# A change to a kernel

A Trainium2 kernel in raw Bass. Each change is traced through the code before it is run; then its result is given, and at the end why.

## The inputs

From the reference program:

~~~python
kernel_name = 'mk_gps_d2_gnn_r16_280b8b'
~~~

The reference program's inputs, by name, type and shape:

~~~text
x: float32 [3125, 256]
src: int32 [50000]
dst: int32 [50000]
edge_type_8: int32 [50000]
L0_gnn_W: float32 [8, 256, 256]
L0_gnn_attn_src: float32 [8, 32]
L0_gnn_attn_dst: float32 [8, 32]
L0_mix_W_qkv: float32 [256, 384]
L0_mix_W_out: float32 [128, 256]
L0_mix_b_out: float32 [256]
L0_ffn_Wr: float32 [256, 8]
L0_ffn_W1s: float32 [256, 1024]
L0_ffn_b1s: float32 [1024]
L0_ffn_W2s: float32 [1024, 256]
L0_ffn_b2s: float32 [256]
L0_ffn_W1p: float32 [8, 256, 1024]
L0_ffn_b1p: float32 [8, 1024]
L0_ffn_W2p: float32 [8, 1024, 256]
L0_ffn_b2p: float32 [8, 256]
L1_gnn_W1: float32 [256, 256]
L1_gnn_b1: float32 [256]
L1_gnn_W2: float32 [256, 256]
L1_gnn_att_src: float32 [256]
L1_gnn_att_dst: float32 [256]
L1_gnn_b2: float32 [256]
L1_mix_w_qkv: float32 [256, 768]
L1_mix_b_qkv: float32 [768]
L1_mix_norm_g: float32 [256]
L1_mix_norm_b: float32 [256]
L1_mix_w_fc1: float32 [256, 768]
L1_mix_b_fc1: float32 [768]
L1_mix_w_fc2: float32 [768, 256]
L1_mix_b_fc2: float32 [256]
L1_ffn_attention_mask: float32 [8, 1, 1, 256]
L1_ffn_wr: float32 [256, 1]
L1_ffn_br: float32 [1]
L1_ffn_w1: float32 [256, 1024]
L1_ffn_b1: float32 [1024]
L1_ffn_w2: float32 [1024, 256]
L1_ffn_b2: float32 [256]
~~~

## The kernel

This version passes the check below. Parts that the changes do not touch are left out, as marked.

~~~python
import itertools
from contextlib import ExitStack, contextmanager
import concourse.bass as bass
from concourse import mybir
ALU = mybir.AluOpType
ACT = mybir.ActivationFunctionType
AX = mybir.AxisListType
F32 = mybir.dt.float32
I32 = mybir.dt.int32
BF16 = mybir.dt.bfloat16
P = 128
N = 3125
D = 256
DC = D // P
NT = (N + P - 1) // P
NP = NT * P
# ... lines 17 to 21 left out
CH = 16
# ... lines 23 to 25 left out
def before(u, slots, unroll=U):
# ... lines 27 to 30 left out
def earlier(i, u, slots, unroll=U):
# ... lines 32 to 45 left out
def stage(nc, *names):
    here = next(STAGES)
    sems = [nc.alloc_semaphore(f"{n}_{here}") for n in names]
# ... lines 49 to 66 left out
    def sb(self, name, shape, dt=F32):
        return self.ctx.enter_context(self.nc.sbuf_tensor(name, shape, dt))
# ... lines 69 to 73 left out
        self.mean2, self.mean, self.gap, self.gap2, self.m2, self.var, self.sd, self.r0, self.r1, self.r2, self.r3, self.rs = (
            m.sb(tag + n, [P, NT]) for n in ("mean2", "mean", "gap", "gap2", "m2", "var", "sd", "r0", "r1", "r2", "r3", "rs"))
    def variance(self, dve, link, lo, many, made):
        of = slice(lo, lo + many)
        st = self.st[:, of, :]
        mean2, mean, gap, gap2, m2, var = (v[:, of] for v in (self.mean2, self.mean, self.gap, self.gap2, self.m2, self.var))
# ... lines 80 to 87 left out
        of = slice(lo, lo + many)
        var, r0, r1, r2, r3, rs = (v[:, of] for v in (self.var, self.r0, self.r1, self.r2, self.r3, self.rs))
# ... lines 90 to 98 left out
        def _(pool):
            pool.iota(c.iota[:], [[1, P]], 0, 0, allow_small_or_imprecise_dtypes=True)
            pool.iota(part[:], [[0, 1]], 0, 1, allow_small_or_imprecise_dtypes=True)
            pool.iota(c.head[:], [[P, DC], [-D0, H0]], 0, 1, allow_small_or_imprecise_dtypes=True)
            pool.iota(c.token[:], [[P, NT]], 0, 1, allow_small_or_imprecise_dtypes=True).then_inc(iotas, 1)
        @block.sync
        def _(sp):
            full = (NT - 1) * P
            sp.dma_start(x[:, 0:NT - 1, :], x_in[0:full].rearrange("(t p) d -> p t d", p=P)).then_inc(x_loaded, 16)
            sp.wait_ge(x_zeroed, 1)
            sp.dma_start(x[0:TAIL, NT - 1, :], x_in[full:N]).then_inc(x_loaded, 16)
            sp.wait_ge(x_loaded, 32)
# ... lines 111 to 128 left out
        self.iota = m.sb("iota", [P, P])
# ... lines 130 to 132 left out
        self.token = m.sb("token", [P, NT])
# ... lines 134 to 138 left out
def layer_norm(nc, tag, c, x, xnt, xn=None, gain=None, bias=None):
# ... lines 140 to 143 left out
        mean2, mean, gap, gap2, m2, var, vareps, sd, r0, r1, r2, r3, rs = (
            m.sb(tag + n, [P, NT]) for n in ("mean2", "mean", "gap", "gap2", "m2", "var", "vareps", "sd", "r0", "r1", "r2", "r3", "rs"))
# ... lines 146 to 228 left out
        def _(sp):
            sp.dma_start(w[:], a["L0_gnn_W"].rearrange("r o f -> (r o) f").rearrange("(q p) f -> p q f", p=P)).then_inc(w_loaded, 16)
            for s, n in enumerate(("attn_src", "attn_dst")):
                sp.dma_start(av[:, s, :], a["L0_gnn_" + n].rearrange("h d -> (h d)").rearrange("(k p) -> p k", p=P),
                             allow_slow_non_contiguous=True).then_inc(av_loaded, 16)
            sp.dma_start(cat[:, :, CK:CS], a["L0_mix_W_qkv"].rearrange("(k p) j -> p k j", p=P)[:, :, P:3 * P]).then_inc(kv_loaded, 16)
            sp.wait_ge(kv_loaded, 16)
        @block.vector
        def _(dve):
            dve.wait_ge(av_loaded, 32)
            for k in range(DC):
                for s in range(2):
                    dve.tensor_scalar(heads[:, k, s, :], c.head32[:, k, :], av[:, s, k:k + 1], None,
                                      ALU.mult).then_inc(blocked, 1)
# ... lines 243 to 276 left out
HALF = G // 2
# ... lines 278 to 281 left out
CHUNKS = [(lo, min(CH, G - lo)) for lo in range(0, G, CH)]
# ... lines 283 to 286 left out
        self.step = m.sb("e_step", [BH, 2, BLK])
        self.back = m.sb("e_back", [BH, 2, BLK])
        self.first = m.sb("e_first", [BH, 2, BLK])
        self.last = m.sb("e_last", [BH, 2, BLK])
# ... lines 291 to 299 left out
        self.same = m.sb("e_same", [1, G])
# ... lines 301 to 319 left out
        def _(dve):
            dve.memset(raw[:, 1, 1, :], FAR)
            dve.memset(raw[:, 0, 1, :], 0)
            dve.memset(raw[:, 2, 1, :], 0).then_inc(zeroed, 1)
# ... lines 324 to 329 left out
        def _(sp):
            sp.wait_ge(packed_up, 1)
            for h in range(2):
                sp.dma_start(packed[h * BH:(h + 1) * BH], pk[:, h, :]).then_inc(stored, 16)
            sp.wait_ge(stored, 32)
# ... lines 335 to 352 left out
        def _(pe):
            pe.matmul(total[:, 0:NT + 1], c.ones[0:BH, :], cnt[:], start=True, stop=True).then_inc(totalled, 1)
            for q, src in enumerate((rawf[:, 0], vrow)):
                for h in range(2):
                    for k in range(K2):
                        last = pe.transpose(turn[:, q, (h * K2 + k) * P:(h * K2 + k) * P + BH],
                                            src[:, h, k * P:(k + 1) * P], c.ident[0:BH, 0:BH])
                last.then_inc(block_turned, 1)
        @block.scalar
        def _(act):
            for q, dst in enumerate((e.block_src, e.block_row)):
                act.wait_ge(block_turned, q + 1)
                act.copy(dst[:].rearrange("p k (h b) -> p k h b", h=2),
                         turn[:, q, :].rearrange("p (h k b) -> p k h b", h=2, k=K2)[:, :, :, 0:BH]).then_inc(block_kept, 1)
# ... lines 367 to 400 left out
        row = m.sb("g_row", [P, 2], I32)
        below = m.sb("g_below", [P, 2, NB])
        got = m.sb("g_got", [HALF, 2, BLK], I32)
# ... lines 404 to 411 left out
        same = m.sb("g_same", [H0, NB])
        prev = m.sb("g_prev", [H0, NB])
        this = m.sb("g_this", [H0, NB])
        step = m.sb("g_step", [HALF, 2, BLK + 1])
# ... lines 416 to 422 left out
        def _(sp):
            sp.wait_ge(low_made, 1)
            for h in range(2):
                sp.dma_start(low_row[h * BH:(h + 1) * BH], low[:, h, :]).then_inc(rows_out, 16)
            sp.wait_ge(local_cast, 1)
            for h in range(2):
                sp.dma_start(local_row[h * HALF:(h + 1) * HALF], cast[:, h, :]).then_inc(rows_out, 16)
            sp.wait_ge(rows_out, 64)
# ... lines 431 to 588 left out
PARTS = 3
def several(nc, engine, row, lo, many, top, waited=False):
# ... lines 591 to 602 left out
VW = H0 * HW
# ... lines 604 to 616 left out
        landed, stored = (landed0, landed1, landed2), (stored0, stored1, stored2)
# ... lines 618 to 621 left out
        of = m.sb("p_of", [P, 2, K2, U, H0 * R0])
# ... lines 623 to 633 left out
        mo = m.sb("p_mo", [P, D])
        ring = m.ps("p_ring", [P, 4, 512])
# ... lines 636 to 646 left out
        def _(pool):
            pool.wait_ge(preset, 1)
            for v in range(UNITS):
                if v >= 2:
                    pool.wait_ge(picked, v - 1)
                pool.tensor_tensor(of[:, v % 2], rid[:].rearrange("p h r -> p (h r)").unsqueeze(1).unsqueeze(1).broadcast_to([P, K2, U, H0 * R0]),
                                   e.rel[:, :, v * U:(v + 1) * U].unsqueeze(3).broadcast_to([P, K2, U, H0 * R0]), ALU.subtract).then_inc(masked, 1)
        @block.sync
        def _(sp):
            sp.dma_start(wq[:], a["L0_mix_W_qkv"].rearrange("(k p) j -> p k j", p=P)[:, :, 0:P]).then_inc(loaded, 16)
            sp.dma_start(wo[:], a["L0_mix_W_out"]).then_inc(loaded, 16)
            units = local_row.rearrange("(b g) e -> b (g e)", g=U)
            for v in range(UNITS):
                if v >= NV:
                    sp.wait_ge(hot, v - NV + 1)
                sp.dma_start(brow[:, v % NV, :], units[v:v + 1].broadcast_to([P, BT * P])).then_inc(landed[v % NV], 16)
# ... lines 663 to 795 left out
        self.block, self.multiplied, self.kept = names
        self.xnt, self.w, self.mask, self.ring = xnt, w, mask, ring
        self.keys, self.vals, self.sc_src, self.sc = keys, vals, sc_src, sc
    def tiles(self, lo, hi):
        multiplied, kept, ring = self.multiplied, self.kept, self.ring
        @self.block.tensor
        def _(pe):
            for t in range(lo, hi):
                if t >= 2:
                    pe.wait_ge(kept, t - 1)
                for k in range(DC):
                    last = pe.matmul(ring[:, t % 2, 0:WIDE], self.xnt[:, k, t * P:(t + 1) * P], self.w[:, k, :], start=(k == 0), stop=(k == DC - 1))
                last.then_inc(multiplied, 1)
        @self.block.scalar
        def _(act):
            for t in range(lo, hi):
                act.wait_ge(multiplied, t + 1)
                act.activation(self.keys[:, t, :], ring[:, t % 2, 0:P], ACT.Identity, bias=self.mask[:, t:t + 1])
                act.copy(self.vals[:, t, :], ring[:, t % 2, P:2 * P])
                act.copy(self.sc_src[:, t, :], ring[:, t % 2, 2 * P:2 * P + R0 * H0])
                act.copy(self.sc[:, t, :], ring[:, t % 2, 2 * P + R0 * H0:WIDE]).then_inc(kept, 1)
# ... lines 817 to 832 left out
    step = 2
    steps = [(h, q) for h in range(2) for q in range(0, channels, step)]
    first = [(h, q, min(step, heads - q)) for h in range(2) for q in range(0, heads, step)]
    per = len(first) // 2
# ... lines 837 to 881 left out
        def _(act):
            for h in range(2):
                act.wait_ge(shifted, h + 1)
                act.activation(s[:, h], s[:, h], ACT.Exp, scale=-1.0).then_inc(exped, 1)
            for n, (h, q) in enumerate(steps):
                act.wait_ge(back_turned, n + 1)
                src = turn[:, n % 2, :].rearrange("p (j k g) -> p k g j", j=step, k=K2)
                act.copy(out[:, :, h * BH:(h + 1) * BH, q:q + step], src[:, :, 0:BH, :]).then_inc(back_kept, 1)
# ... lines 890 to 965 left out
        def _(pool):
            for b in range(NB):
                if b >= slots:
                    pool.wait_ge(freed, b - slots + 1)
                for k in range(K2):
                    pool.indirect_dma_start(rows[:, b % slots, k, :], None, table,
                                            bass.IndirectOffsetOnAxis(index[:, k, b:b + 1], 0)).then_inc(gathered[b % slots], 16)
        @block.sync
        def _(sp):
            for b in range(NB):
                sp.wait_ge(gathered[b % slots], 16 * K2 * (b // slots + 1))
                sp.sem_inc(ready, 1)
                if LAG <= b < NB - slots + LAG:
                    pairs = sp.value_load(e.upto[0:1, b - LAG:b - LAG + 1], min_val=1, max_val=G)
                    sp.wait_ge(weighted, pairs)
                    sp.sem_inc(freed, 1)
# ... lines 982 to 1055 left out
        self.xnt, self.x, self.act_func, self.weights = xnt, x, act_func, weights
        self.fb = weights[2].shape[1]
        steps = []
        for lo in range(0, NT, 2):
# ... lines 1060 to 1062 left out
        for i, step in enumerate(steps):
            self.due[6 + i * (G - 12) // len(steps)].append(step)
    def place(self, m, sems, up_ps):
        self.up, self.shaped, self.down, self.biased, self.added = sems
# ... lines 1067 to 1069 left out
        w1, b1, w2, b2 = self.weights
        for lo, many, f, t in self.due[n]:
# ... lines 1072 to 1090 left out
        w1, b1, w2, b2 = self.weights
        for lo, many, f, t in self.due[n]:
# ... lines 1093 to 1100 left out
        w1, b1, w2, b2 = self.weights
        for lo, many, f, t in self.due[n - 2] if n >= 2 else ():
# ... lines 1103 to 1110 left out
RING, FREE = 28, CH + LEAD
def attend(nc, c, e, xnt, x_in, dst, one, g, bo, table, acc):
# ... lines 1113 to 1115 left out
    first = {lo: pc for pc, (lo, m) in enumerate(CHUNKS)}
    step_of = {lo - LEAD + i: (pc, lo, m, i) for pc, (lo, m) in enumerate(CHUNKS) for i in range(LEAD + 1)}
    with Mem(nc) as m_, stage(nc, "cleared", "ready", "freed", "apart", "hot", "weighted", "multiplied", "summed",
# ... lines 1119 to 1155 left out
        def _(pool):
            for b in range(NB):
                if b >= RING:
                    pool.wait_ge(freed, b - RING + 1)
                for k in range(K2):
                    pool.indirect_dma_start(rows[:, b % RING, k, :], None, table,
                                            bass.IndirectOffsetOnAxis(e.block_row[:, k, b:b + 1], 0)).then_inc(gathered[b % RING], 16)
        @block.sync
        def _(sp):
            for b in range(NB):
                sp.wait_ge(gathered[b % RING], 16 * K2 * (b // RING + 1))
                sp.sem_inc(ready, 1)
                if FREE <= b < NB - RING + FREE:
                    pairs = sp.value_load(e.upto[0:1, b - FREE:b - FREE + 1], min_val=1, max_val=G)
                    sp.wait_ge(weighted, pairs)
                    sp.sem_inc(freed, 1)
# ... lines 1172 to 1300 left out
        def _(dve):
# ... lines 1302 to 1371 left out
            def weigh(n, b):
# ... lines 1373 to 1377 left out
                row = rows[:, bass.ds(b % RING, 1), :, 0:VW].squeeze(1)
# ... lines 1379 to 1397 left out
            blks, tiles = [], []
            for n in range(-LEAD, G + 2):
# ... lines 1400 to 1419 left out
                if n >= 2:
                    if (n - 2) % U == 0:
                        tiles = several(nc, mybir.EngineType.DVE, e.tile, n - 2, U, NT)
# ... lines 1423 to 1426 left out
        def _(pool):
            for t in tensors:
                pool.memset(t, 0.0)
NX = 8
TOP_BIG = 1.0e6
GM = 256
NS = NX
NBIG = 2 * N // GM
NG = NBIG + NS
NSLOT = NBIG * GM + NS * P
HALVES = NSLOT // P
assert (2 * N + NX * (P - 1)) // P <= HALVES and GM == 2 * P and NBIG == 3 * NS and NSLOT % (8 * P) == 0
def route_and_share(nc, c, acc, degree, xnt, x, xn, router, weights, loads, best, slots, expert, rows):
    w1, b1, w2, b2 = weights
# ... lines 1441 to 1447 left out
    half = chunk // 2
    with Mem(nc) as m, stage(nc, "router_loaded", "loaded", "divided", "joined", "stats", "varied", "preset", "rooted", "normed", "turned", "kept",
# ... lines 1450 to 1456 left out
        mo = Moments(m, "r_")
# ... lines 1458 to 1464 left out
        same = m.sb("r_same", [P, NT, NX])
        place = m.sb("r_place", [P, NT, NX])
        first = m.sb("r_first", [P, NT])
# ... lines 1468 to 1480 left out
        row = m.sb("pl_row", [P, 2, NT])
        spare = m.sb("pl_spare", [P, 2, NT])
# ... lines 1483 to 1492 left out
        def _(sp):
            sp.dma_start(wr[:], router, allow_slow_non_contiguous=True).then_inc(router_loaded, 16)
            for dst, of in loads:
                sp.dma_start(dst, of, allow_slow_non_contiguous=True).then_inc(loaded, 16)
# ... lines 1497 to 1546 left out
        def _(act):
# ... lines 1548 to 1561 left out
            for j in range(NT // U):
                for f in range(fb):
                    v = j * fb + f
                    act.wait_ge(up, v + 1)
                    if j and f == 0:
                        act.wait_ge(down, j * U)
                    act.activation(hid[:, f, :].rearrange("p (n t) -> p n t", n=2), up_ps[:, f % 2, :, 0:half],
                                   ACT.Gelu, bias=b1[:, f:f + 1]).then_inc(shaped, 1)
# ... lines 1570 to 1573 left out
        def _(pool):
            pool.memset(minus_half[:], -0.5).then_inc(preset, 1)
            pool.wait_ge(preset, 1)
            for g in range(NT // U):
# ... lines 1578 to 1584 stand in the diff
            done = [0]
            def link(ins):
                done[0] += 1
# ... lines 1588 to 1591 left out
            def add(t):
                dve.tensor_tensor(x[:, t, :], x[:, t, :], b2[:], ALU.add).then_inc(biased, 1)
                dve.wait_ge(biased, t + 1)
                dve.wait_ge(down, t + 1)
                dve.tensor_tensor(x[:, t, :], x[:, t, :], down_ps[:, t % 2, 0:D], ALU.add).then_inc(added, 1)
            def prepare(g):
                of = slice(g * U, (g + 1) * U)
                v = heads[:, of, :, 0:D0]
                dve.tensor_tensor(v, v, den[:, of, :].unsqueeze(3).broadcast_to([P, U, H0, D0]), ALU.mult).then_inc(divided, 1)
# ... lines 1601 to 1607 left out
                for t in range(g * U, (g + 1) * U):
                    dve.bn_stats(mo.st[:, t, :], x[:, t, :]).then_inc(stats, 1)
                dve.wait_ge(stats, (g + 1) * U)
                mo.variance(dve, link, g * U, U, varied)
# ... lines 1612 to 1618 stand in the diff
            link(dve.tensor_scalar(den[:], heads[:, :, :, D0], 1e-12, None, ALU.add))
            link(dve.reciprocal(den[:], den[:]))
            for g in range(3):
# ... lines 1622 to 1638 left out
            dve.tensor_tensor(logits[:], logits[:], wide(top[:]), ALU.subtract).then_inc(lowered, 1)
# ... lines 1640 to 1688 left out
                link(dve.tensor_tensor(mine[:, n], one[:, n], pos[:].rearrange("p e t -> p t e"), ALU.mult))
            link(dve.tensor_reduce(row[:], mine[:], AX.X, ALU.add))
            for n in range(2):
# ... lines 1692 to 1697 stand in the diff
                dve.memset(index[:, NBIG + j:NBIG + j + 2], float(NBIG + j // 2))
            link(dve.tensor_scalar(back[:], c.iota[:, 0:NX], -1.0, float(NS - 1), ALU.mult, ALU.add))
            link(dve.tensor_tensor(less[:], cum_pairs[:].unsqueeze(1).broadcast_to([P, NG, NX]),
# ... lines 1701 to 1705 left out
            dve.tensor_scalar(beyond[:], gid[:, NBIG:NG], float(NX), None, ALU.is_ge)
            link(dve.tensor_tensor(odd_gid[:], odd_gid[:], gid[:, NBIG:NG], ALU.subtract))
            link(dve.tensor_tensor(odd_gid[:], odd_gid[:], beyond[:], ALU.mult))
            link(dve.tensor_tensor(gid[:, NBIG:NG], gid[:, NBIG:NG], odd_gid[:], ALU.add))
            dve.tensor_scalar(expert[:], gid[:], float(NX - 1), None, ALU.min)
            for t in range(PLACED + 1, NT):
# ... lines 1712 to 1726 stand in the diff
            pool.indirect_dma_start(rows, bass.IndirectOffsetOnAxis(slots[:, n, t:t + 1], 0), xn[:, t, :], None).then_inc(scattered, 16)
    pool.wait_ge(scattered, 16 * 2 * NT)
# ... lines 1729 to 1748 stand in the diff
        turn = m.ps("x_turn", [P, DC, GM])
        up_ps = m.ps("x_up", [P, 3, 512])
        down_ps = m.ps("x_down", [P, 2, 512])
        @block.sync
        def _(sp):
            def load_first(i, v):
                b, at, lo, many = v % 2, *where(i, v)
                e = sp.value_load(expert[0:1, bass.ds(at, 1)], min_val=0, max_val=NX - 1)
# ... lines 1757 to 1789 stand in the diff
                b, many = v % 2, gt[v]
                pe.wait_ge(have_rows[b], (i * 2 + v // 2 + 1) * 16)
                pe.wait_ge(kept, i * 4 + v + 1)
                for k in range(DC):
                    for j in range(many):
                        last = pe.transpose(turn[:, k, j * P:(j + 1) * P], xr[:, b, j, k * P:(k + 1) * P], c.ident[:])
                last.then_inc(turned, 1)
            def body(i, more):
                for v in range(4):
# ... lines 1799 to 1801 left out
                    for f in range(fb):
                        pe.wait_ge(shaped, g * fb + f + 1 - before(f, 3, fb) + CREDIT)
# ... lines 1804 to 1806 left out
                        last.then_inc(up, 1)
# ... lines 1808 to 1811 left out
                    pe.wait_ge(shaped, (g + 1) * fb + CREDIT)
                    pe.wait_ge(second[b], (i * 2 + v // 2 + 1) * 32)
                    for j in range(gt[v]):
                        pe.wait_ge(out_made[1 - b], i * 2 + v // 2 + 1)
                        for f in range(fb):
                            last = pe.matmul(down_ps[:, j, 0:D], hid[:, f, j * P:(j + 1) * P], w2[:, b, f, :], start=(f == 0), stop=(f == fb - 1))
                        last.then_inc(down, 1)
# ... lines 1819 to 1823 left out
        def _(act):
# ... lines 1825 to 1828 left out
            def body(i, more):
                for v in range(4):
                    b, width = v % 2, gt[v] * P
                    for f in range(fb):
                        act.wait_ge(up, (i * 4 + v) * fb + f + 1)
                        act.activation(hid[:, f, 0:width], up_ps[:, f % 3, 0:width], ACT.Gelu, bias=b1[:, b, f:f + 1]).then_inc(shaped, 1)
# ... lines 1835 to 1838 left out
            act.sem_inc(kept, 1)
            act.sem_inc(shaped, CREDIT)
            keep_rows(0, 0)
            with act.Fori(0, NS - 1) as i:
                body(i, True)
            body(NS - 1, False)
# ... lines 1845 to 1859 stand in the diff
            block, loaded, cleared, chain, rooted, added, stats, varied, deviated, normed, turned, kept, multiplied, scaled, stored, *got):
        y = m.sb("je_y", [P, depth, 2, D])
        mo = Moments(m, "je_")
# ... lines 1863 to 1879 stand in the diff
            sp.wait_ge(stored, 16 * (NT // U))
        @block.vector
        def _(dve):
# ... lines 1883 to 1887 left out
            def normalise(lo):
# ... lines 1889 to 1893 left out
                for t in range(lo, lo + U):
                    dve.tensor_scalar(xn[:, t, :], x[:, t, :], mo.mean[:, t:t + 1], mo.rs[:, t:t + 1],
                                      ALU.subtract, ALU.mult).then_inc(normed, 1)
            dve.memset(h1[:, NT, :], 0.0).then_inc(cleared, 1)
            link(dve.tensor_scalar(deg[:], degree[:], 1.0, None, ALU.add))
            dve.wait_ge(rooted, 1)
            link(dve.reciprocal(r0[:], root[:]))
            link(dve.tensor_tensor(r1[:], r0[:], r0[:], ALU.mult))
            link(dve.tensor_tensor(r2[:], r1[:], deg[:], ALU.mult))
# ... lines 1903 to 1909 stand in the diff
                    dve.scalar_tensor_tensor(out=x[:, t, :], in0=y[:, t % depth, n, :], scalar=best[:, n, t:t + 1],
                                             in1=x[:, t, :], op0=ALU.mult, op1=ALU.add).then_inc(added, 1)
                dve.wait_ge(added, 2 * t + 2)
                dve.bn_stats(mo.st[:, t, :], x[:, t, :]).then_inc(stats, 1)
# ... lines 1914 to 1936 left out
        def _(act):
            def scale(t):
                act.wait_ge(multiplied, t + 1)
                act.activation(h1[:, t, :], prod[:, t % 3, 0:D], ACT.Identity, scale=dinv[:, t:t + 1]).then_inc(scaled, 1)
# ... lines 1941 to 1955 left out
    t1 = m.sb(tag + "w1", [P, DC, hidden])
# ... lines 1957 to 1966 left out
def mlp(nc, tag, c, xnt, x, act_func, weights, ride=None):
    w1, b1, w2, b2 = weights
    fb = w2.shape[1]
    chunk = U * P
    half = chunk // 2
# ... lines 1972 to 1976 left out
        up_ps = m.ps(tag + "up", [P, 2, 2, 512])
        down_ps = m.ps(tag + "down", [P, 2, 512])
# ... lines 1979 to 1996 left out
        def _(act):
            act.sem_inc(shaped, CREDIT)
            with act.Fori(0, NT // U) as j:
                for f in range(fb):
                    act.wait_ge(up, j * fb + f + 1)
                    act.activation(hid[:, f, :].rearrange("p (n t) -> p n t", n=2), up_ps[:, f % 2, :, 0:half],
                                   act_func, bias=b1[:, f:f + 1]).then_inc(shaped, 1)
# ... lines 2004 to 2021 left out
        def _(sp):
            for dst, src in pairs:
                sp.dma_start(dst, src, allow_slow_non_contiguous=True).then_inc(loaded, 16)
            sp.wait_ge(loaded, 16 * len(pairs))
# ... lines 2026 to 2030 left out
def score2(nc, c, e, att_target, own, local_row, low_row, s, source, banks, room):
# ... lines 2032 to 2037 left out
    with Mem(nc) as m, stage(nc, "hot", "low_hot", "matched", "low_matched", "scored", "masked", "picked", "low_scored", "high_made",
# ... lines 2039 to 2041 left out
        row, low = loads[0:3], loads[3:6]
# ... lines 2043 to 2067 left out
        def _(pe):
            for v in range(units):
# ... lines 2070 to 2078 left out
                if v < UNITS:
                    at = several(nc, mybir.EngineType.PE, e.tile, v * U, U, NT)
# ... lines 2081 to 2103 left out
        def _(act):
            for q in range(2):
                act.wait_ge(red_turned, q + 1)
                act.copy(red[:, q], turn[0:HALF, q, :].rearrange("p (h e) -> p h e", h=2)).then_inc(red_kept, 1)
            for q in range(2):
                act.wait_ge(chosen, q + 1)
                act.copy(s[:, :, q, :], pick[0:BH, q, :].rearrange("p (h e) -> p h e", h=2)).then_inc(s_kept, 1)
# ... lines 2111 to 2150 left out
        def _(sp):
            sp.dma_start(w2e[:, :, 0:D], w2.rearrange("(k p) d -> p k d", p=P)).then_inc(loaded, 16)
            for s, v in enumerate((att_src, att_dst)):
                sp.dma_start(att[:, s, :], row_of(v).broadcast_to([P, D])).then_inc(loaded, 16)
        @block.vector
        def _(dve):
            dve.wait_ge(loaded, 48)
            for s in range(2):
                dve.tensor_tensor(tmp[s][:], w2e[:, :, 0:D], att[:, s, :].unsqueeze(1).broadcast_to([P, DC, D]), ALU.mult).then_inc(multiplied, 1)
            for s in range(2):
                dve.wait_ge(multiplied, s + 1)
                dve.tensor_reduce(w2e[:, :, D + s], tmp[s][:], AX.X, ALU.add)
# ... lines 2163 to 2217 left out
        def _(act):
            for t in range(NT):
                act.wait_ge(turned, t + 1)
                if t >= 3:
                    act.wait_ge(multiplied, t - 2)
                act.activation(ht[:, t % 3, :], turn[:, t % 2, 0:D], ACT.Relu).then_inc(relued, 1)
        @block.sync
        def _(sp):
            for lo in range(0, NT, U):
                sp.wait_ge(kept, lo + U)
                sp.dma_start(table[lo * P:(lo + U) * P].rearrange("(t p) d -> p t d", p=P), out[:, lo:lo + U, 0:D]).then_inc(stored, 16)
            sp.wait_ge(stored, 16 * (NT // U))
H1, D1 = 4, 64
def convolve_and_mix(nc, c, e, xnt, wqkv, bkv, bq, table, acc, x, gain, shift, wqt, g):
# ... lines 2232 to 2242 left out
    with Mem(nc) as m, stage(nc, "ready", "freed", "apart", "hot", "multiplied", "summed", "kv_made", "kv_kept", "in_context",
# ... lines 2244 to 2252 left out
        mean2, mean, gap, gap2, m2, var, vareps, sd, r0, r1, r2, r3, rs = (
            m.sb("cm_" + n, [P, NT]) for n in ("mean2", "mean", "gap", "gap2", "m2", "var", "vareps", "sd", "r0", "r1", "r2", "r3", "rs"))
# ... lines 2255 to 2268 left out
        ring = m.ps("cm_ring", [P, 2, 512])
# ... lines 2270 to 2273 left out
        def _(pool):
            for b in range(NB):
                if b >= SLOTS:
                    pool.wait_ge(freed, b - SLOTS + 1)
                for k in range(K2):
                    pool.indirect_dma_start(rows[:, b % SLOTS, k, :], None, table,
                                            bass.IndirectOffsetOnAxis(e.block_src[:, k, b:b + 1], 0)).then_inc(gathered[b % SLOTS], 16)
        @block.sync
        def _(sp):
            for b in range(NB):
                sp.wait_ge(gathered[b % SLOTS], 16 * K2 * (b // SLOTS + 1))
                sp.sem_inc(ready, 1)
                if LAG <= b < NB - SLOTS + LAG:
                    pairs = sp.value_load(e.upto[0:1, b - LAG:b - LAG + 1], min_val=1, max_val=G)
                    sp.wait_ge(multiplied, pairs)
                    sp.sem_inc(freed, 1)
# ... lines 2290 to 2393 left out
        def _(dve):
# ... lines 2395 to 2400 left out
            for n in range(G):
# ... lines 2402 to 2466 left out
                if n % U == 0:
                    tiles = several(nc, mybir.EngineType.DVE, e.tile, n, U, NT)
# ... lines 2469 to 2474 left out
def finish(nc, c, acc, table, degree, bias, x, xnt, router, mlp_in, w, cnt, gate):
    fb = 8
    half = U * P // 2
# ... lines 2478 to 2488 left out
    with Mem(nc) as m, stage(nc, "fetched0", "fetched1", "router_loaded", "mlp_loaded", "copied", "chain", "joined", "divided",
# ... lines 2490 to 2498 left out
        mo = Moments(m, "fi_")
# ... lines 2500 to 2502 left out
        w1 = m.sb("fi_w1", [P, DC, fb * P])
# ... lines 2504 to 2516 left out
        def _(sp):
            def fetch(g):
                sp.dma_start(h[:, g % 2], table[g * U * P:(g + 1) * U * P].rearrange("(t p) d -> p t d", p=P)).then_inc(fetched[g % 2], 16)
# ... lines 2520 to 2531 left out
        def _(pool):
# ... lines 2533 to 2541 left out
            for q, (lo, hi) in enumerate(chunks):
                tiles = min(4, NT - 4 * q)
# ... lines 2544 to 2626 left out
        def _(dve):
# ... lines 2628 to 2635 left out
            def count(t):
                if t == 0:
                    dve.wait_ge(padded, 2)
                    dve.wait_ge(wide_kept, len(chunks))
                    for q in range(len(chunks)):
                        tiles = min(4, NT - 4 * q)
# ... lines 2642 to 2647 left out
            def prepare(g, *between):
                of = [(u, g * U + u) for u in range(U)]
# ... lines 2650 to 2706 left out
def select_top(nc, c, w, cnt, gate, y, x, out):
    with Mem(nc) as m, stage(nc, "chain", "turned", "added", "stored") as (block, chain, turned, added, stored):
        low, cand, ind, scan, excl, pos, pos2, early, less, tie, sel = (
            m.sb("k_" + n, [P, NT]) for n in ("low", "cand", "ind", "scan", "excl", "pos", "pos2", "early", "less", "tie", "sel"))
        best = m.sb("k_best", [P, 1])
# ... lines 2712 to 2728 left out
        def _(dve):
# ... lines 2730 to 2753 left out
            for t in range(NT):
                dve.scalar_tensor_tensor(out=x[:, t, :], in0=y[:, t, :], scalar=gate[:, t, 0:1], in1=x[:, t, :],
                                         op0=ALU.mult, op1=ALU.add).then_inc(added, 1)
        @block.sync
        def _(sp):
            full = NT - U
            for lo in range(0, full, U):
                sp.wait_ge(added, lo + U)
                sp.dma_start(out[lo * P:(lo + U) * P].rearrange("(t p) d -> p t d", p=P), x[:, lo:lo + U, :]).then_inc(stored, 16)
            sp.wait_ge(added, NT)
            sp.dma_start(out[full * P:(NT - 1) * P].rearrange("(t p) d -> p t d", p=P), x[:, full:NT - 1, :]).then_inc(stored, 16)
            sp.dma_start(out[(NT - 1) * P:N], x[0:TAIL, NT - 1, :]).then_inc(stored, 16)
            sp.wait_ge(stored, (full // U + 2) * 16)
def add(nc, x, y):
    with stage(nc, "added") as (block, added):
        @block.gpsimd
        def _(pool):
            pool.tensor_tensor(x[:], x[:], y[:], ALU.add)
def program(nc, a, out):
# ... lines 2773 to 2780 stand in the diff
    with Mem(nc) as m:
        c = Consts(m)
        x = m.sb("x", [P, NT, D])
        xnt_all = m.sb("xnt", [P, DC, NP])
        xnt = xnt_all[:]
        e = Edges(m)
        degree = m.sb("degree", [P, NT])
        best = m.sb("best", [P, 2, NT])
        slots = m.sb("slots", [P, 2, NT], I32)
        expert = m.sb("expert", [P, NG], I32)
        with Mem(nc) as m0:
# ... lines 2792 to 2795 left out
            spare = x[:].rearrange("p t d -> p (t d)")
            dst = spare[:, 0:K2 * G * H0].rearrange("p (k g h) -> p k g h", k=K2, h=H0)
            one = spare[:, K2 * G * H0:K2 * G * H0 + 2 * BT * P].rearrange("p (b k u q) -> p b k u q", b=2, k=K2, u=U)
            with Mem(nc) as m1:
                target = m1.sb("target0", [P, NT + 1, PARTS, R0 * H0], BF16)
# ... lines 2801 to 2804 left out
                with Mem(nc) as m2:
# ... lines 2806 to 2822 left out
                    with together(nc):
                        totalled, block_kept = turn_blocks(nc, c, rawf, vrow, cnt, e, total, turn)
                        with stage(nc, "multiplied", "front_kept") as names:
                            front = Front(nc, names, xnt, cat[:, :, CK:CEND], c.mask, ring, keys, vals, sc_src, sc)
                        front.tiles(0, AHEAD)
                        joints = find_groups(nc, c, raw, rawf, e, packed, local_row, low_row, total, turn, totalled, block_kept)
                        front.tiles(AHEAD, NT)
                        spread_joints(nc, e, *joints)
                project0(nc, c, a, e, xnt, cat, keys, vals, sc_src, sc, rest, target, values, local_row, dst, g)
# ... lines 2832 to 2838 stand in the diff
        with Mem(nc) as m0:
            run_experts(nc, c, expert_in, expert_out, expert, *(a["L0_ffn_" + n] for n in ("W1p", "b1p", "W2p", "b2p")), 1024)
            dinv = m0.sb("dinv", [P, NT])
            bias2 = m0.sb("bias2", [P, D])
            shared = m0.sb("xn1_acc2", [P, (NT + 1) * (D + 2)])
            xn = shared[:, 0:NT * D].rearrange("p (t d) -> p t d", d=D)
            target = m0.sb("target2", [P, NT + 1, PARTS, 2], BF16)
            own = m0.sb("own2", [P, PARTS, NT], BF16)
            weights, loads = mlp_weights(m0, "ff1_", 768, *(a["L1_mix_" + n] for n in ("w_fc1", "b_fc1", "w_fc2", "b_fc2")))
            with Mem(nc) as m1:
                h1 = m1.sb("h1", [P, NT + 1, D])
# ... lines 2850 to 2852 left out
                with Mem(nc) as m2:
# ... lines 2854 to 2858 left out
                    with Mem(nc) as m3:
                        w1 = m3.sb("gw1", [P, DC, D])
                        with together(nc):
# ... lines 2862 to 2868 stand in the diff
                    with together(nc):
                        fold_scores(nc, w2e, a["L1_gnn_W2"], a["L1_gnn_att_src"], a["L1_gnn_att_dst"], (wqt, g))
                        load(nc, (bias1[:], row_of(a["L1_gnn_b1"]).broadcast_to([P, D])),
                             (bias2[:], row_of(a["L1_gnn_b2"]).broadcast_to([P, D])), *loads)
                        convolve_and_mix(nc, c, e, xnt, wqkv, bkv, bq, rows1, h1, xn, gain, shift, wqt, g)
# ... lines 2874 to 2876 left out
            with Mem(nc) as m1:
# ... lines 2878 to 2882 left out
                with together(nc):
                    made = score2(nc, c, e, target, own, local_row, low_row, s2, source, banks, shared)
# ... lines 2885 to 2914 left out
~~~

## The check

Each version is built for the chip and then run in the instruction-level simulator with its race detector on. The run must end, and the outputs must be finite and agree with the reference within bounds. A version can fail by a data race, a semaphore race, a deadlock, NaN or inf, wrong values, a read of memory that it has not written, or a refusal by the build. The simulator fills memory that was never written with NaN and refuses most reads of bytes that still belong to an earlier tile. The race detector takes semaphore waits and drains, with what follows from them, as order. Queue order serves between TensorE's matmuls and transposes, except in the row-tile case below; on another engine it does not order a compute instruction's write after an earlier compute instruction's read, whatever the distance. It also counts as data races, when nothing orders them, two engines on one PSUM bank and 32-partition quadrant, reads included; two matmuls from different row tiles of one tiling mode into one bank and quadrant; and two Pool instructions in which different Q7 cores both read or both write the same 16 partitions, the cores being counted from each operand's start partition. A wait on an engine's compute instruction covers its earlier compute instructions. Most reads of SBUF or PSUM bytes last written under another tensor's name are refused, padding included.

## Change 1, to the kernel above

~~~diff
--- before.py
+++ after.py
@@ -1578,7 +1578,7 @@
                 of = slice(g * U, (g + 1) * U)
                 pool.wait_ge(varied, g + 1)
                 pool.tensor_tensor(mo.r0[:, of], mo.var[:, of], minus_half[:], ALU.pow).then_inc(rooted, 1)
-            pool.wait_ge(placed, 1)
+            pool.wait_ge(placed, 3)
             scatter_tokens(pool, xn, slots, rows, scattered)
         @block.vector
         def _(dve):
@@ -1612,7 +1612,7 @@
                 dve.wait_ge(rooted, g + 1)
                 mo.refine(dve, link, g * U, U)
                 for t in range(g * U, (g + 1) * U):
-                    dve.tensor_scalar(xn[:, t, :], x[:, t, :], mo.mean[:, t:t + 1], mo.rs[:, t:t + 1],
+                    dve.tensor_scalar(xn[:, t, 0:D], x[:, t, :], mo.mean[:, t:t + 1], mo.rs[:, t:t + 1],
                                       ALU.subtract, ALU.mult).then_inc(normed, 1)
             heads = acc[:, 0:NT, 0:VW].rearrange("p t (h w) -> p t h w", w=HW)
             dve.tensor_copy(degree[:], acc[:, 0:NT, VW])
@@ -1692,6 +1692,8 @@
                 link(dve.tensor_tensor(row[:, n], row[:, n], spare[:, n], ALU.subtract))
                 link(dve.tensor_tensor(row[:, n], row[:, n], c.valid[:], ALU.mult))
                 link(dve.tensor_tensor(row[:, n], row[:, n], spare[:, n], ALU.add))
+            dve.tensor_scalar(xn[:, :, D], c.token[:], 1.0, None, ALU.add).then_inc(placed, 1)
+            dve.tensor_copy(xn[:, :, D + 1], row[:, 0]).then_inc(placed, 1)
             dve.tensor_copy(slots[:], row[:]).then_inc(placed, 1)
             dve.tensor_copy(index[:, 0:NBIG], c.iota[:, 0:NBIG])
             for j in range(0, NS, 2):
@@ -1712,15 +1714,16 @@
                 add(t)
 def zero_rows(nc, rows, out_rows):
     with Mem(nc) as m, stage(nc, "zeroed", "stored") as (block, zeroed, stored):
-        z = m.sb("z_z", [P, 8, D])
+        z = m.sb("z_z", [P, 8, D + 2])
         @block.gpsimd
         def _(pool):
             pool.memset(z[:], 0.0).then_inc(zeroed, 1)
             pool.wait_ge(zeroed, 1)
             for q in range(NSLOT // (8 * P)):
                 pool.dma_start(rows[q * 8 * P:(q + 1) * 8 * P].rearrange("(k p) d -> p k d", p=P), z[:]).then_inc(stored, 16)
-            pool.dma_start(out_rows[NSLOT:].rearrange("(k p) d -> p k d", p=P), z[:, 0:2]).then_inc(stored, 16)
-            pool.wait_ge(stored, 16 * (NSLOT // (8 * P) + 1))
+            for n in range(1, 3):
+                pool.dma_start(out_rows[n * NP - P:n * NP], z[:, 0, 0:D]).then_inc(stored, 16)
+            pool.wait_ge(stored, 16 * (NSLOT // (8 * P) + 2))
 def scatter_tokens(pool, xn, slots, rows, scattered):
     for n in range(2):
         for t in range(NT):
@@ -1729,20 +1732,25 @@
 def run_experts(nc, c, rows, out_rows, expert, w1p, b1p, w2p, b2p, hidden):
     fb = hidden // P
     gt = (2, 2, 2, 1)
+    tiles = [sum(gt[b::2]) for b in range(2)]
     def where(i, v):
         if v < 3:
             return i * 3 + v, (i * 3 + v) * GM, 2
         return i + NBIG, i * P + NBIG * GM, 1
-    with Mem(nc) as m, stage(nc, "loaded0", "loaded1", "second0", "second1", "turned", "kept", "up", "shaped", "down", "out0", "out1",
+    with Mem(nc) as m, stage(nc, "loaded0", "loaded1", "second0", "second1", "turned", "kept", "up", "shaped", "down", "numbered", "located", "addressed", "out0", "out1",
                              "stored0", "stored1", "rows0", "rows1") as (
-            block, loaded0, loaded1, second0, second1, turned, kept, up, shaped, down, out0, out1, stored0, stored1, rows0, rows1):
+            block, loaded0, loaded1, second0, second1, turned, kept, up, shaped, down, numbered, located, addressed, out0, out1, stored0, stored1, rows0, rows1):
         loaded, second, out_made, stored = (loaded0, loaded1), (second0, second1), (out0, out1), (stored0, stored1)
         have_rows = (rows0, rows1)
         w1 = m.sb("x_w1", [P, 2, DC, hidden])
         w2 = m.sb("x_w2", [P, 2, fb, D])
         b1 = m.sb("x_b1", [P, 2, fb])
         b2 = m.sb("x_b2", [P, 2, D])
-        xr = m.sb("x_xr", [P, 2, 2, D])
+        xr = m.sb("x_xr", [P, 2, 2, D + 2])
+        number = m.sb("x_number", [P, HALVES])
+        spare = m.sb("x_spare", [P, HALVES])
+        first, used, at, place = (m.sb("x_" + n, [P, 2, 2]) for n in ("first", "used", "at", "place"))
+        target = m.sb("x_target", [P, 2, 2], I32)
         xt = m.sb("x_xt", [P, 2, DC, GM])
         hid = m.sb("x_hid", [P, fb, GM])
         y = m.sb("x_y", [P, 2, 2, D])
@@ -1757,33 +1765,40 @@
                 sp.dma_start(xr[:, b, 0:many], rows[bass.ds(lo, many * P)].rearrange("(k p) d -> p k d", p=P)).then_inc(have_rows[b], 16)
                 sp.dma_start(w1[:, b], w1p[e].rearrange("(k p) f -> p k f", p=P)).then_inc(loaded[b], 16)
                 sp.dma_start(b1[:, b], b1p[e].rearrange("(k p) -> p k", p=P), allow_slow_non_contiguous=True).then_inc(loaded[b], 16)
-            def load_second(i, v):
+            def load_second(i, v, made):
                 b, at, lo, many = v % 2, *where(i, v)
                 e = sp.value_load(expert[0:1, bass.ds(at, 1)], min_val=0, max_val=NX - 1)
+                if made is not None:
+                    sp.wait_ge(out_made[b], made)
                 sp.dma_start(w2[:, b], w2p[e].rearrange("(k p) f -> p k f", p=P)).then_inc(second[b], 16)
                 sp.dma_start(b2[:, b], b2p[e].rearrange("(a d) -> a d", a=1).broadcast_to([P, D])).then_inc(second[b], 16)
-            def save(i, v):
-                b, at, lo, many = v % 2, *where(i, v)
-                sp.wait_ge(out_made[b], i * 2 + v // 2 + 1 + b)
-                sp.dma_start(out_rows[bass.ds(lo, many * P)].rearrange("(k p) d -> p k d", p=P), y[:, b, 0:many]).then_inc(stored[b], 16)
             def turn_over(i, v):
+                sp.wait_ge(addressed, i * 4 + v + 1)
                 sp.wait_ge(shaped, (i * 4 + v + 1) * fb + CREDIT)
                 load_first(i + v // 2, (v + 2) % 4)
-                save(i, v)
-                load_second(i + v // 2, (v + 2) % 4)
+                load_second(i + v // 2, (v + 2) % 4, i * 2 + v // 2 + 1 + v % 2)
             for b in range(2):
-                sp.sem_inc(stored[b], 16)
                 load_first(0, b)
-                load_second(0, b)
+                load_second(0, b, None)
             with sp.Fori(0, NS - 1) as i:
                 for v in range(4):
                     turn_over(i, v)
             for v in range(2):
                 turn_over(NS - 1, v)
-            for v in range(2, 4):
-                save(NS - 1, v)
+        @block.gpsimd
+        def _(pool):
+            pool.iota(number[:], [[P, HALVES]], 0, 1, allow_small_or_imprecise_dtypes=True)
+            pool.iota(spare[:], [[P, HALVES]], 2 * NP, 1, allow_small_or_imprecise_dtypes=True).then_inc(numbered, 1)
+            def scatter(i, v):
+                b = v % 2
+                pool.wait_ge(out_made[b], i * 2 + v // 2 + 1 + b)
+                for j in range(gt[v]):
+                    pool.indirect_dma_start(out_rows, bass.IndirectOffsetOnAxis(target[:, b, j:j + 1], 0), y[:, b, j, :], None).then_inc(stored[b], 16)
+            for i in range(NS):
+                for v in range(4):
+                    scatter(i, v)
             for b in range(2):
-                sp.wait_ge(stored[b], 16 * (2 * NS + 1))
+                pool.wait_ge(stored[b], 16 * NS * tiles[b])
         @block.tensor
         def _(pe):
             def turn_rows(i, v):
@@ -1845,15 +1860,37 @@
         @block.vector
         def _(dve):
             dve.sem_inc(out_made[1], 1)
-            with dve.Fori(0, NS) as i:
+            dve.wait_ge(numbered, 1)
+            def body(i, begun):
                 for v in range(4):
-                    b = v % 2
-                    dve.wait_ge(stored[b], (i * 2 + v // 2 + 1) * 16)
-                    for j in range(gt[v]):
+                    b, many = v % 2, gt[v]
+                    of = slice(0, many)
+                    half = (i * 3 + v) * 2 if v < 3 else i + 2 * NBIG
+                    step = (i * 4 + v) * 4
+                    token, home = xr[:, b, of, D], xr[:, b, of, D + 1]
+                    dve.wait_ge(have_rows[b], (i * 2 + v // 2 + 1) * 16)
+                    if begun or v >= 2:
+                        dve.wait_ge(stored[b], i * (16 * tiles[b]) + 16 * (v // 2) * gt[b])
+                    dve.tensor_tensor(first[:, b, of], home, number[:, bass.ds(half, many)], ALU.is_equal).then_inc(located, 1)
+                    dve.tensor_scalar(used[:, b, of], token, 0.0, None, ALU.is_gt)
+                    dve.scalar_tensor_tensor(out=at[:, b, of], in0=token, scalar=float(NP - 1), in1=spare[:, bass.ds(half, many)],
+                                             op0=ALU.add, op1=ALU.subtract).then_inc(located, 1)
+                    dve.wait_ge(located, step + 2)
+                    dve.scalar_tensor_tensor(out=at[:, b, of], in0=first[:, b, of], scalar=float(-NP), in1=at[:, b, of],
+                                             op0=ALU.mult, op1=ALU.add).then_inc(located, 1)
+                    dve.wait_ge(located, step + 3)
+                    dve.tensor_tensor(place[:, b, of], at[:, b, of], used[:, b, of], ALU.mult).then_inc(located, 1)
+                    dve.wait_ge(located, step + 4)
+                    dve.tensor_tensor(target[:, b, of], place[:, b, of], spare[:, bass.ds(half, many)], ALU.add).then_inc(addressed, 1)
+                    dve.wait_ge(addressed, i * 4 + v + 1)
+                    for j in range(many):
                         dve.wait_ge(down, i * sum(gt) + sum(gt[0:v]) + j + 1)
                         last = dve.tensor_tensor(y[:, b, j, :], down_ps[:, j, 0:D], b2[:, b, :], ALU.add)
                     last.then_inc(out_made[b], 1)
-def join_experts(nc, c, x, slots, best, out_rows, degree, dinv, w1, w1_in, xn, xnt, h1, table):
+            body(0, False)
+            with dve.Fori(1, NS) as i:
+                body(i, True)
+def join_experts(nc, c, x, best, out_rows, degree, dinv, w1, w1_in, xn, xnt, h1, table):
     depth = 4
     with Mem(nc) as m, stage(nc, "loaded", "cleared", "chain", "rooted", "added", "stats", "varied", "deviated", "normed", "turned", "kept",
                              "multiplied", "scaled", "stored", *(f"got{s}" for s in range(depth))) as (
@@ -1863,17 +1900,17 @@
         deg, root, r0, r1, r2, r3 = (m.sb("je_d" + n, [P, NT]) for n in ("deg", "root", "r0", "r1", "r2", "r3"))
         turn = m.ps("je_turn", [P, 2, 512])
         prod = m.ps("je_prod", [P, 3, 512])
-        @block.gpsimd
-        def _(pool):
-            for t in range(NT):
-                if t >= depth:
-                    pool.wait_ge(added, 2 * (t - depth + 1))
-                for n in range(2):
-                    pool.indirect_dma_start(y[:, t % depth, n, :], None, out_rows,
-                                            bass.IndirectOffsetOnAxis(slots[:, n, t:t + 1], 0)).then_inc(got[t % depth], 16)
         @block.sync
         def _(sp):
+            by_tile = out_rows[0:2 * NP].rearrange("(n t p) d -> t p n d", n=2, p=P)
+            def fetch(t):
+                sp.dma_start(y[:, t % depth], by_tile[t]).then_inc(got[t % depth], 16)
+            for t in range(depth):
+                fetch(t)
             sp.dma_start(w1[:], w1_in).then_inc(loaded, 16)
+            for t in range(depth, NT):
+                sp.wait_ge(added, 2 * (t - depth + 1))
+                fetch(t)
             for lo in range(0, NT, U):
                 sp.wait_ge(scaled, lo + U)
                 sp.dma_start(table[lo * P:(lo + U) * P].rearrange("(t p) d -> p t d", p=P), h1[:, lo:lo + U, :]).then_inc(stored, 16)
@@ -1903,7 +1940,7 @@
             link(dve.tensor_scalar(r3[:], r2[:], -0.5, 1.5, ALU.mult, ALU.add))
             link(dve.tensor_tensor(dinv[:], r0[:], r3[:], ALU.mult))
             for t in range(NT):
-                dve.wait_ge(got[t % depth], 32 * (t // depth + 1))
+                dve.wait_ge(got[t % depth], 16 * (t // depth + 1))
                 for n in range(2):
                     if n:
                         dve.wait_ge(added, 2 * t + 1)
@@ -2773,8 +2810,8 @@
     packed = nc.dram_tensor("packed", [NB, BLK], I32).ap()
     local_row = nc.dram_tensor("local_row", [G, BLK], BF16).ap()
     low_row = nc.dram_tensor("low_row", [NB, BLK], BF16).ap()
-    expert_in = nc.dram_tensor("expert_in", [NSLOT + 2 * P, D], F32).ap()
-    expert_out = nc.dram_tensor("expert_out", [NSLOT + 2 * P, D], F32).ap()
+    expert_in = nc.dram_tensor("expert_in", [NSLOT + 2 * P, D + 2], F32).ap()
+    expert_out = nc.dram_tensor("expert_out", [2 * NP + NSLOT, D], F32).ap()
     rows1 = nc.dram_tensor("rows1", [NP, D], F32).ap()
     rows2 = nc.dram_tensor("rows2", [NP, D], F32).ap()
     values = nc.dram_tensor("values0", [R0 * NP, RW], F32).ap()
@@ -2832,7 +2869,7 @@
             with Mem(nc) as m1:
                 acc0 = m1.sb("acc0", [P, NT + 1, VW + 1])
                 attend(nc, c, e, xnt, a["x"], dst, one, g, bo, values, acc0[:])
-                xn = m1.sb("xn0", [P, NT, D])
+                xn = m1.sb("xn0", [P, NT, D + 2])
                 weights, loads = mlp_weights(m1, "ff0_", 1024, *(a["L0_ffn_" + n] for n in ("W1s", "b1s", "W2s", "b2s")))
                 route_and_share(nc, c, acc0, degree, xnt, x, xn, a["L0_ffn_Wr"].rearrange("(k p) e -> p k e", p=P), weights, loads,
                                 best, slots, expert, expert_in)
@@ -2862,7 +2899,7 @@
                             load(nc, (wqkv[:], a["L1_mix_w_qkv"].rearrange("(k p) j -> p k j", p=P)),
                                  (bkv[:], row_of(a["L1_mix_b_qkv"][D:3 * D])), (bq[:], columns_of(a["L1_mix_b_qkv"][0:D])),
                                  (gain[:], columns_of(a["L1_mix_norm_g"])), (shift[:], columns_of(a["L1_mix_norm_b"])))
-                            join_experts(nc, c, x, slots, best, expert_out, degree, dinv, w1,
+                            join_experts(nc, c, x, best, expert_out, degree, dinv, w1,
                                          a["L1_gnn_W1"].rearrange("(k p) d -> p k d", p=P), xn, xnt, h1, rows1)
                     wqt = m2.sb("wqt1", [P, DC, D])
                     g = m2.sb("g1", [P, DC, D])
~~~

### Trace

1. The hunks in order.
 - `route_and_share`, Pool: the wait on `placed` goes from 1 to 3.
 - The normalise write is narrowed to `xn[:, t, 0:D]`.
 - Two DVE writes to `xn` columns D and D+1, each incrementing `placed`.
 - `zero_rows`: `z` becomes [P,8,D+2], and two row blocks of `out_rows` are zeroed.
 - `run_experts`: semaphores `numbered`, `located`, `addressed`; wider `xr`; tiles `number`, `spare`, `first`, `used`, `at`, `place`, `target`.
 - SP: `save` removed, new waits. Pool: iotas and scatters. DVE: address arithmetic, loop peeled.
 - `join_experts`: Pool gathers replaced by SP loads; `got` counts 16 rather than 32.
 - DRAM shapes and `xn0` widened; `slots` no longer passed to the join.

2. Constants: N=3125, NT=25, NP=3200, NBIG=6250//256=24, NS=8, NSLOT=6144+1024=7168, HALVES=56. `tiles`=[4,3], a total of 7 per `i`, and 8·7=56 halves.

3. `placed`. The column-D write, the column-D+1 write and `slots` each add 1, all on DVE in order, so `pool.wait_ge(placed, 3)` means all three are complete. Are the columns of `xn` fully written before `xn[:, t, :]` is scattered? Columns 0:D come from the earlier DVE normalise, covered by the same wait; D and D+1 have [P,25] shapes matching `c.token` and `row[:, 0]`. The last `row` write goes through `link`, whose body is partly left out; the `slots` copy has the same dependence. PE transposes read only columns below D, so the new writes do not overlap those reads.

4. `zero_rows`. Row stores: 7168/1024=7, each [P,8,258] on both sides. The extra stores are n=1, rows 3072..3199, and n=2, rows 6272..6399, each 128 × 256. The wait is 16·(7+2)=144 for 9 DMAs. The counts agree.

5. Addresses. The row at slot s holds token+1 and the slot of copy 0. `number` is h·128+p. For v<3, `half`=(3i+v)·2 and lo=(3i+v)·256=half·128; for v=3, `half`=i+48 and lo=i·128+6144. So `number` is the row's own slot and `spare` is 6400+s.
 `at` = token+1+3199−spare = token+3200−spare, less 3200 where `first` is 1. Times `used`, plus `spare`: copy 0 gives token, copy 1 gives 3200+token, and an empty slot gives 6400+s. The maximum is 6400+7167=13567, below 2·3200+7168=13568. All are exact in fp32, and `target` is I32. Empty slots hold zeros from `zero_rows`, finite. Within one DMA the targets are distinct, which the Trainium skill's DMA page requires of a scatter.

6. DVE chain. Per step `located` gains 4: `first`, `at`, second `at`, `place`. At i=0,v=0 the waits are 2, 3, 4; at i=3,v=2, step=56 with waits 58, 59, 60; at i=7,v=3, step=124 and waits up to 128. `used` has no increment, but it precedes `at`, whose increment covers it. After `target`, `dve.wait_ge(addressed, i * 4 + v + 1)` closes the reads of `place`, `used` and `first` before a later step rewrites them. `number` and `spare`: the `numbered` increment is on the second iota, and it covers the first. Both iotas start at partition 0 in separate tensors, so the Q7 cores do not cross.

7. Could Pool read `target` or `y` before they are finished? Scatter waits `out_made[b]` at 2i+v//2+1+b; the +b matches `dve.sem_inc(out_made[1], 1)`. That increment is on the last `y` add, later on DVE than `target` and the first add. Covered.

8. Could DVE overwrite `target` or `y` while a scatter still reads? The wait is i·16·tiles[b]+16·(v//2)·gt[b]. For b=0: i=0,v=2 → 32, one step of two DMAs; i=1,v=0 → 64; i=7,v=2 → 480. For b=1: i=0,v=3 → 32; i=1,v=1 → 48, after 2+1 DMAs; i=7,v=3 → 368. Each equals everything issued so far, since the next scatter on that side waits for a later `out_made`. So partial DMA counts cannot satisfy it early. The unguarded first trips at v=0,1 touch fresh slots. The final waits are 512 and 384, matching 32 and 24 DMAs.

9. `xr` has a new reader, DVE. Does `load_first` overwrite it too soon? `turn_over` first waits `addressed` 4i+v+1, past the reads of `token` and `home`, and `shaped` as before for the PE side. DVE waits `have_rows[b]` at (2i+v//2+1)·16; the next load on that side cannot start until that DVE step has passed. At v=3 only one half is loaded and only `of`=0:1 is read.

10. The removed `save` carried the `out_made` wait that protected `w2` and `b2`. `load_second` receives made = 2i+v//2+1+v%2 and waits it before either load: i=0,v=1 waits 2, which is one real increment plus the initial one. `y` reuse, formerly through SP's `stored`, is step 8. The initial loads pass None, with nothing to overwrite.

11. Deadlock question. SP at step v waits `addressed(v)`, needing DVE to finish v−1 and scatters of v−2. DVE v−1 needs `down(v-1)`, whose `w2` was requested in `turn_over(v-3)`. PE turning v+1 needs rows from `turn_over(v-1)`, needing `addressed(v-1)` and so output v−2, earlier on PE. Every edge goes to an earlier step or to earlier work of the same step; no cycle appears. SP's last calls, v=0,1 at i=7, load v=2,3; DVE goes on without further SP work.

12. Join. Does every row fetched have a writer? Tokens 0..3124 of both copies come from experts, provided each gets one slot; padding rows 3125..3199 and 6325..6399 come from step 4. The overlap at rows 3072..3124 is ordered by the completed zeroing before the experts. The Pool end waits finish the scatters before the join.
 `by_tile[t]` is [P,2,256], matching `y[:, t % depth]`. One DMA gives 16, so the wait is 16·(t//4+1): t=0 → 16, t=24 → 112, seven loads of slot 0. Reuse: t=4 waits `added` 2, t=24 waits 42, covering both reads of t=20. `w1` is requested before these waits, and stores come later without gating `scaled` in the printed lines.

13. Legality and space. DVE operands are SBUF fp32 at partition 0, with free-axis dynamic slices. Pool touches no PSUM. Growth is 200 bytes for `xn0`, 64 for `z`, and about 0.6 KiB in `run_experts`.

14. The riskiest new access is DVE's rewrite of `target` and `y` beside Pool's scatters; the exact `stored[b]` count closes it. The `xr` read is closed by `addressed`, and output padding by the two zero stores. No fault stands in the printed lines; the forecast is a pass, with small doubt over left-out lines and total space.

Verdict before the run: it passes the check (chance of passing: 85 in 100).

### Result

The version passed the check. It also gave the right result on a Trainium2 chip.

## Why change 1 passed

A near version failed with a data race:

~~~text
RaceCondition: Single-core race (core 0)
WRITE(expert_out) without proper synchronization with prior op WRITE(expert_out) that updates stored0_14 to 64, but this WRITE only waited on stored0_14 >= 32 since its last clear or decrement (57 increments before that are not counted). Both are SDMA packets (numbered per (queue, engine) ring, over the whole run, in the order their producers registered them): prior is packet #458 on SWDGE queue 0 (qPoolDynamic) engine 8; current is packet #459 on SWDGE queue 0 (qPoolDynamic) engine 8: same ring (engine 8), but no packet from #458 up to (not including) #459 carries DMB or WB, and a bit on the  [cut]
[cut]
~~~

From that version to this one:

~~~diff
--- before.py
+++ after.py
@@ -1749,5 +1749,5 @@
         xr = m.sb("x_xr", [P, 2, 2, D + 2])
         number = m.sb("x_number", [P, HALVES])
-        nowhere = m.sb("x_nowhere", [P, 1])
+        spare = m.sb("x_spare", [P, HALVES])
         first, used, at, place = (m.sb("x_" + n, [P, 2, 2]) for n in ("first", "used", "at", "place"))
         target = m.sb("x_target", [P, 2, 2], I32)
@@ -1789,5 +1789,5 @@
         def _(pool):
             pool.iota(number[:], [[P, HALVES]], 0, 1, allow_small_or_imprecise_dtypes=True)
-            pool.iota(nowhere[:], [[0, 1]], 2 * NP, 1, allow_small_or_imprecise_dtypes=True).then_inc(numbered, 1)
+            pool.iota(spare[:], [[P, HALVES]], 2 * NP, 1, allow_small_or_imprecise_dtypes=True).then_inc(numbered, 1)
             def scatter(i, v):
                 b = v % 2
@@ -1874,5 +1874,6 @@
                     dve.tensor_tensor(first[:, b, of], home, number[:, bass.ds(half, many)], ALU.is_equal).then_inc(located, 1)
                     dve.tensor_scalar(used[:, b, of], token, 0.0, None, ALU.is_gt)
-                    dve.tensor_scalar(at[:, b, of], token, float(NP - 1), nowhere[:, 0:1], ALU.add, ALU.subtract).then_inc(located, 1)
+                    dve.scalar_tensor_tensor(out=at[:, b, of], in0=token, scalar=float(NP - 1), in1=spare[:, bass.ds(half, many)],
+                                             op0=ALU.add, op1=ALU.subtract).then_inc(located, 1)
                     dve.wait_ge(located, step + 2)
                     dve.scalar_tensor_tensor(out=at[:, b, of], in0=first[:, b, of], scalar=float(-NP), in1=at[:, b, of],
@@ -1881,5 +1882,5 @@
                     dve.tensor_tensor(place[:, b, of], at[:, b, of], used[:, b, of], ALU.mult).then_inc(located, 1)
                     dve.wait_ge(located, step + 4)
-                    dve.tensor_scalar(target[:, b, of], place[:, b, of], nowhere[:, 0:1], None, ALU.add).then_inc(addressed, 1)
+                    dve.tensor_tensor(target[:, b, of], place[:, b, of], spare[:, bass.ds(half, many)], ALU.add).then_inc(addressed, 1)
                     dve.wait_ge(addressed, i * 4 + v + 1)
                     for j in range(many):
@@ -2811,5 +2812,5 @@
     low_row = nc.dram_tensor("low_row", [NB, BLK], BF16).ap()
     expert_in = nc.dram_tensor("expert_in", [NSLOT + 2 * P, D + 2], F32).ap()
-    expert_out = nc.dram_tensor("expert_out", [2 * NP + P, D], F32).ap()
+    expert_out = nc.dram_tensor("expert_out", [2 * NP + NSLOT, D], F32).ap()
     rows1 = nc.dram_tensor("rows1", [NP, D], F32).ap()
     rows2 = nc.dram_tensor("rows2", [NP, D], F32).ap()
~~~

The weakest place is between the scatters into `expert_out`. Pool issues those of one step, and of neighbouring steps, with no wait on each other, so no row may have two writers. `pool.iota(spare[:], [[P, HALVES]], 2 * NP, 1, ...)` gives slot s the row 6400+s, and the last add on `target` sends each unused slot there. Used rows go to token or 3200+token. All targets therefore differ, up to 13567 in a tensor of 13568 rows.

The near version had `nowhere`, 6400+p, in a tensor of 2·3200+128=6528 rows. Every empty slot on partition p shared one row. Its message names two writes to `expert_out`, one raising `stored0` to 64, the other having waited only for 32. In the first trip, 64 is the second scatter of v=2. The other is likely the v=3 scatter, whose `out_made[1]` wait carries DVE's knowledge of `stored[0]` at 32 only. The DMA page agrees with the message: one ring does not order two writes.

`by_tile` reads only rows 0 to 6399, so the shared rows were never read; the near version's effect on a chip is not run.

The trace in hindsight. The forecast was right. Step 5 decided it: its targets, token, 3200+token and 6400+s, are distinct over the whole run. It drew that conclusion only "Within one DMA", so the risk between unordered scatters was left unstated, and step 14 named the reuse of `target` and `y` instead; steps 7 and 8 close that reuse correctly. Step 13 is false: "DVE operands are SBUF fp32"; the new output `target` is I32, as step 5 says. The other numbers recount. Step 3 rested on the left-out body of `link`, step 12 on the slot assignment and the unprinted call of `zero_rows`. The result settles these doubts and total space for this run.

To carry over. When a gather is replaced by indirect scatters that are not ordered with each other, check that their targets differ across all DMAs in flight, dump rows for unused slots included, even if nothing reads those rows.
